# A change to a kernel

A Trainium2 kernel in raw Bass. Each change is traced through the code before it is run; then its result is given, and at the end why.

## The inputs

From the reference program:

~~~python
kernel_name = 'mk_xattn_ffn_d1_seqx_r4_8eb517'
~~~

The reference program's inputs, by name, type and shape:

~~~text
x: float32 [16, 256, 256]
ctx_1024: float32 [16, 256, 256]
L0_xattn_Wq1: float32 [256, 512]
L0_xattn_Wk1: float32 [256, 512]
L0_xattn_Wv1: float32 [256, 512]
L0_xattn_Wk2: float32 [256, 512]
L0_xattn_Wv2: float32 [256, 512]
L0_xattn_Wo: float32 [512, 256]
L0_xattn_bo: float32 [256]
L0_ffn_shared_w1: float32 [512, 256]
L0_ffn_shared_w2: float32 [256, 512]
L0_ffn_expert_w1: float32 [8, 512, 256]
L0_ffn_expert_w2: float32 [8, 256, 512]
L0_ffn_router_w: float32 [8, 256]
L0_ffn_ln_gamma: float32 [256]
L0_ffn_ln_beta: float32 [256]
~~~

## The kernel

This version passes the check below. Parts that the changes do not touch are left out, as marked.

~~~python
from contextlib import ExitStack
import concourse.bass as bass
from concourse import mybir
F32 = mybir.dt.float32
F16 = mybir.dt.float16
F32R = mybir.dt.float32r
I32 = mybir.dt.int32
U32 = mybir.dt.uint32
ALU = mybir.AluOpType
ACT = mybir.ActivationFunctionType
AX = mybir.AxisListType
P = 128
B, T, D = 16, 256, 256
HEADS, DH = 8, 64
INNER = HEADS * DH
KEYS = 2 * T
DC = D // P
IC = INNER // P
TB = T // P
KB = KEYS // P
UNITS = TB * HEADS
E, FW = 8, 512
FC = FW // P
EPS = 1e-5
QSCALE = DH ** -0.5
HSCALE = 16.0
RSCALE = 64.0
WSCALE = 64.0
TILES = B * TB
SLOTS = TILES + E - 1
RING = 8
# ... lines 32 to 38 stand in the diff
TAIL_AT = {3: OT0, 4: WO0, 6: OT1, 7: WO1, 10: HT, 13: UP0, 14: UP1}
DOWN_AT = 2
TAIL = 8
HT_AT = next(u for u in TAIL_AT if TAIL_AT[u] == HT)
# ... lines 43 to 52 stand in the diff
def xattn_ffn(nc, x, ctx_in, wq1, wk1, wv1, wk2, wv2, wo, bo, sw1, sw2, ew1, ew2, router_w, gamma, beta, out):
    rows = nc.dram_tensor("rows", [B * T, 2 * D], F32, kind="Internal").ap()
    with ExitStack() as ctx:
        def sb(name, shape, dt):
            return ctx.enter_context(nc.sbuf_tensor(name, shape, dt))
        def bank(name):
            return ctx.enter_context(nc.psum_tensor(name, [P, 512], F32))
        def sem(name):
            return ctx.enter_context(nc.semaphore(name))
        ident = sb("ident", [P, P], F32)
# ... lines 63 to 66 left out
        minus_half = sb("minus_half", [P, TB], F32)
# ... lines 68 to 74 left out
        up_scale = sb("up_scale", [P, E + 1, FC], F32)
# ... lines 76 to 79 left out
        bo_row = sb("bo_row", [P, D], F32)
        rw_hi = sb("rw_hi", [P, DC, E], F16)
        rw_lo = sb("rw_lo", [P, DC, E], F16)
        x_in = sb("x_in", [P, TB, D], F32)
        c_in = sb("c_in", [P, TB, D], F32)
        x1 = sb("x1", [P, TB, D], F32)
        st1 = sb("st1", [P, TB, 6], F32)
        mv1 = sb("mv1", [P, TB, 2], F32)
        ve1 = sb("ve1", [P, TB], F32)
        rs1 = sb("rs1", [P, TB], F32)
        neg_mean1 = sb("neg_mean1", [P, TB], F32)
# ... lines 91 to 100 stand in the diff
        w_abs = sb("w_abs", [P, FC], F32)
# ... lines 102 to 111 stand in the diff
        ot_hi = sb("ot_hi", [P, IC, P], F16)
        ot_lo = sb("ot_lo", [P, IC, P], F16)
        xb = sb("xb", [P, TB, D], F32)
        x2 = sb("x2", [P, TB, D], F32)
        st2 = sb("st2", [P, TB, 6], F32)
        mv2 = sb("mv2", [P, TB, 2], F32)
        ve2 = sb("ve2", [P, TB], F32)
        rs2 = sb("rs2", [P, TB], F32)
        neg_mean2 = sb("neg_mean2", [P, TB], F32)
        shift2 = sb("shift2", [P, TB], F32)
        row = sb("row", [P, TB, 2 * D], F32)
        ht = sb("ht", [P, DC, T], F32)
        ht_hi = sb("ht_hi", [P, DC, T], F16)
        ht_lo = sb("ht_lo", [P, DC, T], F16)
        logits = sb("logits", [P, TILES, E], F32)
        th = sb("th", [P, 2, T], F32)
        gate = [sb(f"gate{i}", [P, 2, T], F32) for i in range(2)]
        g_hi = sb("g_hi", [P, FC, T], F16)
# ... lines 130 to 137 stand in the diff
        const_ready = sem("const_ready")
        weights_in = [sem(f"weights_in{i}") for i in range(6)]
# ... lines 140 to 145 left out
        prep_free = sem("prep_free")
        rw_hi_ready = sem("rw_hi_ready")
        diag_ready = sem("diag_ready")
        x_loaded = sem("x_loaded")
        c_loaded = sem("c_loaded")
        stats1 = sem("stats1")
        var1 = sem("var1")
        ve1_ready = sem("ve1_ready")
        rs1_ready = sem("rs1_ready")
        shift1_ready = sem("shift1_ready")
        x1_ready = sem("x1_ready")
# ... lines 157 to 164 stand in the diff
        scale_ready = sem("scale_ready")
        half_ready = sem("half_ready")
        half_up_ready = sem("half_up_ready")
        sign_ready = sem("sign_ready")
        tern_ready = sem("tern_ready")
        tern_moved = sem("tern_moved")
# ... lines 171 to 179 stand in the diff
        t_full = sem("t_full")
        route_full = sem("route_full")
# ... lines 182 to 185 left out
        xr_loaded = sem("xr_loaded")
        xb_ready = sem("xb_ready")
# ... lines 188 to 190 left out
        ve2_ready = sem("ve2_ready")
        rs2_ready = sem("rs2_ready")
        shift2_ready = sem("shift2_ready")
        hn_ready = sem("hn_ready")
        h_hi_ready = sem("h_hi_ready")
        h_lo_ready = sem("h_lo_ready")
        th_ready = sem("th_ready")
        gate_ready = sem("gate_ready")
        gated = sem("gated")
        g_hi_ready = sem("g_hi_ready")
        g_lo_ready = sem("g_lo_ready")
        shared_ready = sem("shared_ready")
        r_ready = sem("r_ready")
        rows_stored = sem("rows_stored")
# ... lines 205 to 232 left out
        def at_least(eng, s, value):
            if isinstance(value, int) and value <= 0:
                return
            eng.wait_ge(s, value)
# ... lines 237 to 251 left out
        def is_static(b):
            return isinstance(b, int)
        def has_front(b):
            return not is_static(b) or b + 1 < B
        def has_attention(b):
            return not is_static(b) or 0 <= b < B
        def has_tail(b):
            return not is_static(b) or 1 <= b <= B
        def has_down(b):
            return not is_static(b) or b >= 2
        def units_of(b):
            return range(UNITS)
        def matrix_of(f):
            return 1 if is_static(f) and f == 0 else f + 2
        def split_product(o, pairs):
            terms = [t for (lh, ll, rh, rl) in pairs for t in ((lh, rh), (lh, rl), (ll, rh))]
            for n, (l, r) in enumerate(terms):
                mm = nc.tensor.matmul(o, l, r, start=(n == 0), stop=(n == len(terms) - 1))
            return mm
        x_v = x.rearrange("b (t p) d -> b p t d", p=P)
        c_v = ctx_in.rearrange("b (t p) d -> b p t d", p=P)
        rows_v = rows.rearrange("(b t p) d -> b p t d", p=P, t=TB)
        ew1_v = ew1.rearrange("e (c p) d -> e p c d", p=P)
        ew2_v = ew2.rearrange("e (c p) f -> e p c f", p=P)
        raw_up = w_raw[:, :].rearrange("p (c d) -> p c d", c=FC)
        raw_down = w_raw[:, :].rearrange("p (c f) -> p c f", c=DC)
        fb2 = [a[:, :].rearrange("p (c t) -> p c t", c=2) for a in FB]
        fb_heads = [a[:, :].rearrange("p (h d) -> p h d", h=HEADS) for a in FB]
# ... lines 280 to 287 stand in the diff
            return ap.rearrange(form).bitcast(F32)
        map_columns = TILES * 2 * SLOTS
# ... lines 290 to 296 stand in the diff
            room[1] -= n
            return room[0][:, room[1]:room[1] + n]
        scale_terms = piece(SLOTS * FC * E).rearrange("p (c a e) -> p c a e", a=SLOTS, c=FC)
        score_e, hot, exps, incl, counts, place = (piece(TILES * E).rearrange("p (t e) -> p t e", e=E) for _ in range(6))
        steps32 = piece(E * TILES).rearrange("p (e t) -> p e t", e=E)
# ... lines 302 to 310 left out
        p_hi, p_lo = (piece(TILES // 2).bitcast(F16) for _ in range(2))
        iota_lane = x_in[:, 0, 0:P]
        iota_tile = x_in[:, 0, P:P + SLOTS]
        iota_tiles128 = x_in[:, 1, 0:TILES]
        iota_tile1 = x_in[:, 1, 32:32 + TILES]
# ... lines 316 to 329 stand in the diff
        g_rows = [g_ring[:, i, :] for i in range(RING)]
        iota_expert = iota_lane[:, 0:E]
        e_htf = [ht[:, :, 0:P], ht[:, :, P:2 * P]]
        e_hth = [ht_hi[:, :, 0:P], ht_hi[:, :, P:2 * P]]
        e_htl = [ht_lo[:, :, 0:P], ht_lo[:, :, P:2 * P]]
# ... lines 335 to 342 stand in the diff
        @block.sync
        def _(sp):
            sp.dma_start(c_in[:, :, :], c_v[0]).then_inc(c_loaded, 16)
            sp.dma_start(x_in[:, :, :], x_v[0]).then_inc(x_loaded, 16)
# ... lines 347 to 349 left out
            sp.dma_start(raw_up, sw1.rearrange("(c p) d -> p c d", p=P)).then_inc(raw_loaded, 16)
            sp.dma_start(landing[5].rearrange("p (c n) -> p c n", c=IC),
                         wo.rearrange("(c p) n -> p c n", p=P)).then_inc(weights_in[5], 16)
            sp.dma_start(rw_raw, router_w).then_inc(rw_in, 16)
            sp.dma_start(bo_raw, bo.rearrange("(a n) -> a n", a=1)).then_inc(bo_in, 16)
# ... lines 355 to 396 stand in the diff
            g = nc.gpsimd
            g.memset(ident[:, :], 0.0).then_inc(const_ready, 1)
# ... lines 399 to 402 left out
            g.memset(minus_half[:, :], -0.5).then_inc(const_ready, 1)
# ... lines 404 to 409 left out
            def number_lines():
                pool.wait_ge(x1_ready, B)
                g.iota(iota_lane, [[1, P]], base=0, channel_multiplier=0,
                       allow_small_or_imprecise_dtypes=True).then_inc(iota_ready, 1)
                g.iota(iota_tile, [[1, SLOTS]], base=0, channel_multiplier=0,
                       allow_small_or_imprecise_dtypes=True).then_inc(iota_ready, 1)
                g.iota(iota_tiles128, [[P, TILES]], base=0, channel_multiplier=0,
                       allow_small_or_imprecise_dtypes=True).then_inc(iota_ready, 1)
                g.iota(iota_tile1, [[1, TILES]], base=1, channel_multiplier=0,
                       allow_small_or_imprecise_dtypes=True).then_inc(iota_ready, 1)
                g.iota(iota_down, [[-1, E]], base=E, channel_multiplier=0,
                       allow_small_or_imprecise_dtypes=True).then_inc(iota_ready, 1)
                g.iota(iota_p, [[1, 1]], base=0, channel_multiplier=1,
                       allow_small_or_imprecise_dtypes=True).then_inc(iota_ready, 1)
# ... lines 424 to 474 stand in the diff
            pool.wait_ge(table_ready, 1)
            def gather(a):
                if a >= RING:
                    pool.wait_ge(e_out, a - RING + 1)
                g.indirect_dma_start(out=g_rows[a % RING], out_offset=None, in_=rows,
                                     in_offset=bass.IndirectOffsetOnAxis(ap=slot_idx[:, a:a + 1], axis=0),
                                     bounds_check=B * T - 1, oob_is_err=False).then_inc(gathered[a % RING], 16)
            for a in range(RING):
                gather(a)
            for a in range(SLOTS):
                pool.wait_ge(e_out, a + 1)
                g.indirect_dma_start(out=out, out_offset=bass.IndirectOffsetOnAxis(ap=slot_idx[:, a:a + 1], axis=0),
                                     in_=e_res[a % OUTS], in_offset=None,
                                     bounds_check=B * T - 1, oob_is_err=False).then_inc(stored[a % OUTS], 16)
                if a + RING < SLOTS:
                    gather(a + RING)
            for i in range(OUTS):
                pool.wait_ge(stored[i], 16 * len(range(i, SLOTS, OUTS)))
        @block.scalar
        def _(act):
            a_ = nc.scalar.activation
# ... lines 496 to 510 left out
            def prep_act(j):
                if j == SHARED_UP:
                    ternary_move((prep_full, j + 1), E, False, tb16, prep_free)
                elif j == ROUTER_W:
                    act.wait_ge(prep_full, j + 1)
                    tbr = TBK[:, 0:DC * E].rearrange("p (c e) -> p c e", c=DC)
                    a_(rw_hi[:, :, :], tbr, ACT.Copy, scale=RSCALE).then_inc(rw_hi_ready, 1)
                elif j == BIAS:
                    act.wait_ge(prep_full, j + 1)
                    a_(bo_row[:, :], TBK[:, 0:D], ACT.Copy).then_inc(prep_free, 1)
                elif j == SHARED_DOWN:
                    ternary_move((prep_full, j + 1), E, True, tb16, prep_free)
                else:
                    act.wait_ge(prep_full, j + 1)
                    a_(shared_row[:, :], TBK[:, 0:D], ACT.Copy).then_inc(prep_free, 1)
                    act.wait_ge(gb_in, 32)
                    act.wait_ge(half_up_ready, 1)
            def front_hi(b, par, e, j):
                f, fp = b + 1, 1 - par
                k = (j + fp) % 2
                if j == QUANT:
                    ternary_move((f_full, f * FRONT + QUANT + 1), e, fp == 1, fb16[k], tern_moved)
                    return
                act.wait_ge(f_full, f * FRONT + j + 1)
                if j in (FC_CTX, FC_X):
                    lo = T if j == FC_CTX else 0
# ... lines 537 to 553 stand in the diff
                last.then_inc(done, 1)
            def normalise_front(b):
                act.wait_ge(shift1_ready, b + 2)
                at_least(act, f_hi, (b + 1) * SPLIT)
                normalise([x1[:, 0, :], x1[:, 1, :]], x_in, rs1, shift1, x1_ready)
            def layernorm_tail(b):
                t = b - 1
                act.wait_ge(shift2_ready, t + 1)
                at_least(act, rows_stored, t * 16)
                normalise([row[:, 0, D:2 * D], row[:, 1, D:2 * D]], x2, rs2, shift2, hn_ready)
            def gate_hi(b, n):
                t = b - 1
                act.wait_ge(gated, t * 2 + n + 1)
                a_(g_hi[:, 2 * n:2 * n + 2, :], gate[n][:, :, :], ACT.Copy).then_inc(g_hi_ready, 1)
            def row_sums(n, down):
                cols, width = (DC, FW) if down else (FC, D)
                if is_static(n) and n < 3:
                    act.wait_ge(*((raw_by_pool, n * 16) if n else (raw_loaded, 16)))
                else:
                    act.wait_ge(raw_loaded, (n - 1) * 16)
# ... lines 574 to 578 left out
            def tail_act(b, j):
# ... lines 580 to 584 left out
                elif j == HT:
# ... lines 586 to 590 left out
                    a_(ht_hi[:, :, :], ht[:, :, :], ACT.Copy).then_inc(h_hi_ready, 1)
# ... lines 592 to 597 left out
            def body(b, par, e):
                for u in units_of(b):
                    g = b * UNITS + u
                    if is_static(b) and b == B and u == HT_AT + 3:
                        act.wait_ge(dve_step, 2)
                        a_(exps, exps, ACT.Exp, scale=1.0 / RSCALE).then_inc(exps_ready, 1)
# ... lines 604 to 611 left out
                    if is_static(b) and b == -1 and u < 6:
                        weight_hi(u)
# ... lines 614 to 630 stand in the diff
                        tail_act(b, TAIL_AT[u - 1])
                    if has_front(b) and u == SUMS_AT and not (is_static(b) and b <= 0):
                        row_sums(matrix_of(b + 1), par == 0)
                    if has_front(b) and u == NORM_X_AT:
# ... lines 635 to 675 left out
        def _(dve):
# ... lines 677 to 745 left out
            def stats_front(b):
                f = b + 1
                dve.wait_ge(x_loaded, (f + 1) * 16)
                for i in range(TB):
                    v.bn_stats(st1[:, i, :], x_in[:, i, :]).then_inc(stats1, 1)
            def variance_front(b):
# ... lines 752 to 756 left out
                v.tensor_scalar(ve1[:, :], mv1[:, :, 1], EPS, None, ALU.add).then_inc(ve1_ready, 1)
                v.tensor_scalar(neg_mean1[:, :], mv1[:, :, 0], -1.0, None, ALU.mult).then_inc(ve1_ready, 1)
            def front_lo(b, par, j):
                f, fp = b + 1, 1 - par
# ... lines 761 to 764 left out
                dve.wait_ge(f_hi, f * SPLIT + n + 1)
                if j in (FC_CTX, FC_X):
                    lo = T if j == FC_CTX else 0
                    v.tensor_tensor(xt_lo[:, :, lo:lo + T], fb2[k], xt_hi[:, :, lo:lo + T], ALU.subtract)\
                        .then_inc(f_lo, 1)
                elif j in (V0, V1, V2, V3):
                    jb = {V0: 0, V1: 1, V2: 2, V3: 3}[j]
                    v.scalar_tensor_tensor(v_st[fp][:, 1, jb, :, 0:DH], fb_heads[k], 1.0 / WSCALE,
# ... lines 773 to 784 stand in the diff
                v.reciprocal(inv_sum[:, :], sums[:, 4 * k:4 * k + 4]).then_inc(inv_ready, 1)
                dve.wait_ge(inv_ready, n + 1)
                dst = o_sb[:, k // 2, (k % 2) * 4 * DH:(k % 2 + 1) * 4 * DH].rearrange("p (h d) -> p h d", h=4)
                v.tensor_tensor(dst, o4[:, :, 0:DH], inv_sum[:, :].unsqueeze(2).broadcast_to([P, 4, DH]), ALU.mult)\
                    .then_inc(normed, 1)
# ... lines 790 to 794 left out
            def tail_dve(b, j):
                t = b - 1
                if j in (OT0, OT1):
                    dve.wait_ge(ot_hi_ready, t * 2 + (j == OT1) + 1)
                    v.tensor_tensor(ot_lo[:, :, :], TBK[:, :].rearrange("p (c t) -> p c t", c=IC),
                                    ot_hi[:, :, :], ALU.subtract).then_inc(ot_lo_ready, 1)
                elif j in (WO0, WO1):
                    i = int(j == WO1)
                    dve.wait_ge(t_full, t * TAIL + j + 1)
                    if i == 0:
                        dve.wait_ge(xb_ready, t + 1)
# ... lines 806 to 912 left out
            def body(b, par, e):
                for u in units_of(b):
# ... lines 915 to 919 left out
                    if is_static(b) and b == B and u == 14:
                        count_tokens()
                    if is_static(b) and b == B + 1 and u == 1:
# ... lines 923 to 930 stand in the diff
                        tail_dve(b - 1, DOWN)
                    if has_front(b) and u - 1 in FRONT_AT:
# ... lines 933 to 946 stand in the diff
                        if u == 1:
                            variance_front(b)
# ... lines 949 to 959 left out
            def split_lo(a, s):
                dve.wait_ge(e_ht_hi, a + 1)
                v.tensor_tensor(e_htl[s], e_htf[s], e_hth[s], ALU.subtract).then_inc(e_ht_lo, 1)
            def gate_up(a, s):
                dve.wait_ge(e_up_full, a + 1)
                sc = tile_scale[:, bass.ds(a, 1), :].rearrange("p a c -> p (a c)")
                v.tensor_tensor(e_up[s].rearrange("p (c t) -> p c t", c=FC),
                                PT[s][:, :].rearrange("p (c t) -> p c t", c=FC),
                                spread(sc, [P, FC, P], 2), ALU.mult).then_inc(e_u, 1)
# ... lines 969 to 1003 left out
        def _(pe):
# ... lines 1005 to 1029 left out
            def front_job(b, par, j):
# ... lines 1031 to 1041 left out
                if j in (FC_CTX, FC_X):
                    if j == FC_X:
                        pe.wait_ge(x1_ready, f + 1)
                    src = c_in if j == FC_CTX else x1
# ... lines 1046 to 1049 left out
                elif j in (V0, V1, V2, V3):
                    jb = {V0: 0, V1: 1, V2: 2, V3: 3}[j]
# ... lines 1052 to 1062 left out
                else:
                    cols = slice((j - K0) * P, (j - K0 + 1) * P)
                    for n, w in enumerate((WK1, WK2)):
                        last = split_product(fb2[k][:, n, :], [(w_hi[:, w, c, cols], w_lo[:, w, c, cols],
# ... lines 1067 to 1103 stand in the diff
                mm(S[0][:, 0:TILES * E], below16[:, :], hot16, start=True, stop=True)
                mm(S[1][:, 0:TILES * E], ones16[:, :], hot16, start=True, stop=True).then_inc(ranks_ready, 1)
            def route(src):
                for i in range(TB):
                    tok = slice(i * P, (i + 1) * P)
# ... lines 1109 to 1112 left out
            def tail_job(b, j):
# ... lines 1114 to 1119 left out
                if j in (OT0, OT1):
                    i = int(j == OT1)
                    pe.wait_ge(normed, t * 4 + 2 * i + 2)
# ... lines 1123 to 1141 left out
                elif j in (UP0, UP1):
                    if j == UP0:
                        pe.wait_ge(h_lo_ready, t + 1)
# ... lines 1145 to 1150 left out
                else:
                    pe.wait_ge(g_lo_ready, t * 2 + 2)
                    for i in range(TB):
                        tok = slice(i * P, (i + 1) * P)
                        for c in range(FC):
# ... lines 1156 to 1180 stand in the diff
                        tail_job(b - 1, DOWN)
                    if is_static(b) and b == B and u == HT_AT + 1:
                        pe.wait_ge(h_lo_ready, B)
                        route(FB[0]).then_inc(route_full, 1)
                    if is_static(b) and b == B and u == 13:
                        ranks()
                    if is_static(b) and b <= 0 and u in PREP_AT[b]:
# ... lines 1188 to 1195 stand in the diff
                for i in range(TILES):
                    last = mm(TBK[:, n * 2 * SLOTS:(n + 1) * 2 * SLOTS].rearrange("p (g a) -> p g a", g=2),
                              lane_hot[:, i, :], m[:, i, :, :], start=(i == 0), stop=(i == TILES - 1))
# ... lines 1199 to 1258 left out
~~~

## The check

Each version is built for the chip and then run in the instruction-level simulator with its race detector on. The run must end, and the outputs must be finite and agree with the reference within bounds. A version can fail by a data race, a semaphore race, a deadlock, NaN or inf, wrong values, a read of memory that it has not written, or a refusal by the build. The simulator fills memory that was never written with NaN and refuses most reads of bytes that still belong to an earlier tile.

## Change 1, to the kernel above

~~~diff
--- before.py
+++ after.py
@@ -32,7 +32,7 @@
 OUTS = 4
 ABSENT = 8192
 FC_CTX, V2, FC_X, V3, Q0, Q1, K0, K1, K2, K3, V0, QUANT, V1 = range(13)
-FRONT_AT = {0: FC_CTX, 2: V2, 3: FC_X, 5: V3, 6: Q0, 8: Q1, 9: K0, 10: K1, 11: K2, 12: K3, 13: V0, 14: QUANT, 15: V1}
+FRONT_AT = {2: FC_CTX, 4: V2, 5: FC_X, 6: V3, 7: Q0, 8: Q1, 9: K0, 10: K1, 11: K2, 12: K3, 13: V0, 14: QUANT, 15: V1}
 FRONT = 13
 SPLIT = 12
 OT0, WO0, OT1, WO1, HT, UP0, UP1, DOWN = range(8)
@@ -43,10 +43,15 @@
 LATE = (99,)
 NORM_X_AT = 2
 NORM_H_AT = 9
-GATE_HI_AT = {14: 0}
+GATE_HI_AT = {15: 0}
 SUMS_AT = 1
 QUANTISE_AT = {4: 0, 7: 1, 10: 2}
 SHARED_Q = 2
+NU = B * UNITS
+LAG = 4
+PT_RING = 6
+PROBS_RING = 3
+HL_RING = 4
 ROUTER_W, BIAS, SHARED_UP, SHARED_DOWN, SHARED_ROW = range(5)
 PREP_AT = {-1: {6: ROUTER_W, 7: BIAS, 8: SHARED_UP}, 0: {4: SHARED_DOWN, 6: SHARED_ROW}}
 PREP = 5
@@ -91,10 +96,8 @@
         shift1 = sb("shift1", [P, TB], F32)
         xt_hi = sb("xt_hi", [P, DC, KEYS], F16)
         xt_lo = sb("xt_lo", [P, DC, KEYS], F16)
-        q_stage = [sb(f"q_stage{i}", [P, 2, 2, T], F16) for i in range(2)]
-        k_stage = [sb(f"k_stage{i}", [P, 2, KEYS], F16) for i in range(3)]
-        q_st = [sb(f"q_st{i}", [P, HEADS, 2, T], F16) for i in range(2)]
-        k_st = [sb(f"k_st{i}", [P, HEADS, KEYS], F16) for i in range(2)]
+        q_st = sb("q_st", [P, 2, 2, IC, T], F16)
+        k_st = [sb(f"k_st{i}", [P, 2, IC, KEYS], F16) for i in range(2)]
         v_st = [sb(f"v_st{i}", [P, 2, KB, HEADS, DH], F16) for i in range(2)]
         pause = sb("pause", [P, 1], F32)
         w_raw = sb("w_raw", [P, 1024], F32)
@@ -102,10 +105,10 @@
         w_half = sb("w_half", [P, 2, FC], F32)
         above = sb("above", [P, 1024], F16)
         under = sb("under", [P, 1024], F16)
-        probs = [sb(f"probs{i}", [P, KEYS], F32) for i in range(2)]
+        probs = [sb(f"probs{i}", [P, KEYS], F32) for i in range(PROBS_RING)]
         neg_max = sb("neg_max", [P, 4], F32)
-        pt_hi = [sb(f"pt_hi{i}", [P, KB, P], F16) for i in range(2)]
-        pt_lo = [sb(f"pt_lo{i}", [P, KB, P], F16) for i in range(2)]
+        p_split = [sb(f"p_split{i}", [P, 2, KEYS], F16) for i in range(HL_RING)]
+        pt = sb("pt", [P, PT_RING, 2 * KB, P], F16)
         sums = sb("sums", [P, UNITS], F32)
         inv_sum = sb("inv_sum", [P, 4], F32)
         o_sb = sb("o_sb", [P, TB, INNER], F32)
@@ -130,8 +133,8 @@
         g_lo = sb("g_lo", [P, FC, T], F16)
         rw_raw = gate[0][0:E, 0, :]
         bo_raw = gate[1][0:1, 0, :]
-        S = [bank("S0"), bank("S1")]
-        PT = [bank("PT0"), bank("PT1")]
+        S = [bank(f"S{i}") for i in range(4)]
+        PT = S[2:4]
         O = bank("O")
         FB = [bank("FB0"), bank("FB1")]
         TBK = bank("TBK")
@@ -157,8 +160,6 @@
         f_full = sem("f_full")
         f_hi = sem("f_hi")
         f_lo = sem("f_lo")
-        q_stacked = [sem("q_stacked0"), sem("q_stacked1")]
-        k_stacked = [sem(f"k_stacked{i}") for i in range(IC)]
         raw_loaded = sem("raw_loaded")
         raw_by_pool = sem("raw_by_pool")
         abs_ready = sem("abs_ready")
@@ -171,9 +172,9 @@
         scores_ready = sem("scores_ready")
         max_ready = sem("max_ready")
         probs_ready = sem("probs_ready")
-        pt_ready = sem("pt_ready")
-        pt_hi_ready = sem("pt_hi_ready")
-        pt_lo_ready = sem("pt_lo_ready")
+        p_hi_ready = sem("p_hi_ready")
+        p_lo_ready = sem("p_lo_ready")
+        pt_in = [sem(f"pt_in{i}") for i in range(PT_RING)]
         pv_done = sem("pv_done")
         inv_ready = sem("inv_ready")
         normed = sem("normed")
@@ -280,8 +281,8 @@
         fb16 = [a[:, :].bitcast(F16) for a in FB]
         tb16 = TBK[:, :].bitcast(F16)
         tb2 = TBK[:, :].rearrange("p (c t) -> p c t", c=2)
-        landing = [k_st[0][:, 0:4, :], k_st[0][:, 4:8, :], k_st[1][:, 0:4, :], k_st[1][:, 4:8, :],
-                   q_st[1][:, 0:4, :, :].rearrange("p h a t -> p h (a t)"), q_st[1][:, 4:8, :, :].rearrange("p h a t -> p h (a t)")]
+        landing = [k_st[0][:, 0, :, :], k_st[0][:, 1, :, :], k_st[1][:, 0, :, :], k_st[1][:, 1, :, :],
+                   v_st[1][:, 0, :, :, :].rearrange("p k h d -> p k (h d)"), v_st[1][:, 1, :, :, :].rearrange("p k h d -> p k (h d)")]
         landing = [a.rearrange("p a b -> p (a b)").bitcast(F32) for a in landing]
         diag = row[:, 0, 0:2 * P].rearrange("p (c t) -> p c t", c=DC)
         def as_floats(ap, form):
@@ -290,7 +291,7 @@
         spare = [as_floats(v_st[1][:, :, :, :, :], "p a b h t -> p (a b h t)"),
                  as_floats(v_st[0][:, :, :, :, :], "p a b h t -> p (a b h t)")[:, map_columns // 2:],
                  above[:, :].bitcast(F32), under[:, :].bitcast(F32)]
-        spare += [as_floats(a[:, :, :, :], "p c k t -> p (c k t)") for a in q_stage]
+        spare += [as_floats(a[:, :, :], "p a k -> p (a k)") for a in p_split[0:2]]
         spare = [[a, a.shape[1]] for a in spare]
         def piece(n):
             room = next(a for a in spare if a[1] >= n)
@@ -316,14 +317,14 @@
         iota_down = x_in[:, 1, 64:64 + E]
         iota_p = x_in[:, 1, 96:97]
         ones32 = x_in[:, 1, 128:128 + TILES]
-        lane_hot = q_st[0][:, :, :, :].rearrange("p a h t -> p (a h t)").rearrange("p (t l) -> p t l", l=P)
+        lane_hot = pt[:, 0:4, :, :].rearrange("p r k t -> p (r k) t")
         tile_hot = w_raw[:, :].bitcast(F16)[:, 0:TILES * SLOTS].rearrange("p (t a) -> p t a", a=SLOTS)
-        map_ids = q_st[1][:, :, :, :].rearrange("p a h t -> p (a h t)")[:, 0:TILES * 2 * SLOTS]\
+        map_ids = q_st[:, :, :, :, :].rearrange("p i a c t -> p (i a c t)")[:, 0:TILES * 2 * SLOTS]\
             .rearrange("p (t g a) -> p t g a", g=2, a=SLOTS)
         map_probs = v_st[0][:, :, :, :, :].rearrange("p a b h t -> p (a b h t)")[:, 0:TILES * 2 * SLOTS]\
             .rearrange("p (t g a) -> p t g a", g=2, a=SLOTS)
-        diag_all = k_st[1][:, :, :].rearrange("p a b -> p (a b)").bitcast(F32)
-        row_scales = k_st[0][:, :, :].rearrange("p a b -> p (a b)").bitcast(F32)\
+        diag_all = k_st[1][:, :, :, :].rearrange("p a b c -> p (a b c)").bitcast(F32)
+        row_scales = k_st[0][:, :, :, :].rearrange("p a b c -> p (a b c)").bitcast(F32)\
             .rearrange("p (e d) -> p e d", e=E)
         g_ring = w_split[:, :, :, :, :].rearrange("p a n c m -> p (a n c m)").bitcast(F32)[:, 0:RING * 2 * D]\
             .rearrange("p (r d) -> p r d", r=RING)
@@ -335,8 +336,8 @@
         e_up = [x1[:, 0:2, :].rearrange("p a b -> p (a b)"), x2[:, 0:2, :].rearrange("p a b -> p (a b)")]
         e_tanh = [xb[:, :, :].rearrange("p a b -> p (a b)"), c_in[:, :, :].rearrange("p a b -> p (a b)")]
         e_gate = [o_sb[:, 0, :], o_sb[:, 1, :]]
-        e_gh = [k_stage[0][:, 0, :], k_stage[0][:, 1, :]]
-        e_gl = [k_stage[1][:, 0, :], k_stage[1][:, 1, :]]
+        e_gh = [pt[:, 4, 0:4, :].rearrange("p k t -> p (k t)"), pt[:, 4, 4:8, :].rearrange("p k t -> p (k t)")]
+        e_gl = [pt[:, 5, 0:4, :].rearrange("p k t -> p (k t)"), pt[:, 5, 4:8, :].rearrange("p k t -> p (k t)")]
         e_yv = [w_raw[:, 0:D], w_raw[:, D:2 * D]]
         OE = [O[:, 0:D], FB[1][:, 0:D]]
         e_res = [row[:, i // 2, (i % 2) * D:(i % 2 + 1) * D] for i in range(OUTS)]
@@ -355,42 +356,39 @@
             sp.dma_start(gb[:, 0, :], gamma.rearrange("(c p) -> p c", p=P), allow_slow_non_contiguous=True).then_inc(gb_in, 16)
             sp.dma_start(gb[:, 1, :], beta.rearrange("(c p) -> p c", p=P), allow_slow_non_contiguous=True).then_inc(gb_in, 16)
             sp.dma_start(xb[:, :, :], x_v[0]).then_inc(xr_loaded, 16)
+            def raw_load(f):
+                sp.wait_ge(tern_ready, f + SHARED_Q)
+                e, down = f // 2, f % 2 == 1
+                sp.dma_start(raw_down if down else raw_up, (ew2_v if down else ew1_v)[e]).then_inc(raw_loaded, 16)
+            def turn_probs(g):
+                sp.wait_ge(p_lo_ready, g + 1)
+                if g >= PT_RING:
+                    sp.wait_ge(pv_done, g - PT_RING + 1)
+                sp.dma_start(pt[:, g % PT_RING, :, :], p_split[g % HL_RING][:, :, :].rearrange("p a k -> p (a k)"),
+                             transpose=True).then_inc(pt_in[g % PT_RING], 16)
             def body(b, par, e):
                 f, t, fp = b + 1, b - 1, 1 - par
-                if has_front(b) and not (is_static(b) and b == -1):
-                    at_least(sp, tern_ready, f + SHARED_Q)
-                    src = (ew1_v if fp == 0 else ew2_v)[bass.ds(e, 1)].rearrange("e p c d -> p (e c) d")
-                    sp.dma_start(raw_up if fp == 0 else raw_down, src).then_inc(raw_loaded, 16)
-                if has_front(b):
-                    if not is_static(b) or f + 1 < B:
-                        nb = bass.ds(f + 1, 1)
-                        sp.wait_ge(f_full, f * FRONT + FC_CTX + 1)
-                        sp.dma_start(c_in[:, :, :], c_v[nb].rearrange("b p t d -> p (b t) d")).then_inc(c_loaded, 16)
-                        sp.wait_ge(x1_ready, f + 1)
-                        sp.dma_start(x_in[:, :, :], x_v[nb].rearrange("b p t d -> p (b t) d")).then_inc(x_loaded, 16)
-                if has_down(b):
-                    sp.wait_ge(r_ready, b - 1)
-                    sp.dma_start(rows_v[bass.ds(b - 2, 1)].rearrange("b p t d -> p (b t) d"), row[:, :, :])\
-                        .then_inc(rows_stored, 16)
-                if has_front(b):
-                    for s in range(2):
-                        sp.wait_ge(f_lo, f * SPLIT + Q0 + s + 1)
-                        for odd in range(2):
-                            for half in range(2):
-                                sp.dma_start(q_st[fp][half * DH:(half + 1) * DH, 4 * s + odd:4 * s + odd + 3:2, :, :],
-                                             q_stage[s][odd * DH:(odd + 1) * DH, :, :, :]).then_inc(q_stacked[s], 16)
-                    for c in range(IC):
-                        sp.wait_ge(f_lo, f * SPLIT + K0 + c + 1)
-                        for odd in range(2):
-                            for half in range(2):
-                                sp.dma_start(k_st[fp][half * DH:(half + 1) * DH, 2 * c + odd, :],
-                                             k_stage[c % 3][odd * DH:(odd + 1) * DH, half, :])\
-                                    .then_inc(k_stacked[c], 16)
-                if has_tail(b):
-                    if not is_static(b) or t + 1 < B:
+                for u in units_of(b):
+                    g = b * UNITS + u
+                    if b == 0 and u == 4:
+                        raw_load(1)
+                    if u == 13 and 2 <= b + 2 < B:
+                        raw_load(b + 2)
+                    if has_front(b) and f + 1 < B:
+                        if u == 4:
+                            sp.wait_ge(f_full, f * FRONT + FC_CTX + 1)
+                            sp.dma_start(c_in[:, :, :], c_v[f + 1]).then_inc(c_loaded, 16)
+                        if u == 4:
+                            sp.wait_ge(x1_ready, f + 1)
+                            sp.dma_start(x_in[:, :, :], x_v[f + 1]).then_inc(x_loaded, 16)
+                    if has_down(b) and u == 5:
+                        sp.wait_ge(r_ready, b - 1)
+                        sp.dma_start(rows_v[b - 2], row[:, :, :]).then_inc(rows_stored, 16)
+                    if has_tail(b) and t + 1 < B and u == 9:
                         sp.wait_ge(x2_ready, t * 2 + 2)
-                        sp.dma_start(xb[:, :, :], x_v[bass.ds(t + 1, 1)].rearrange("b p t d -> p (b t) d"))\
-                            .then_inc(xr_loaded, 16)
+                        sp.dma_start(xb[:, :, :], x_v[t + 1]).then_inc(xr_loaded, 16)
+                    if 0 <= g - 1 < NU:
+                        turn_probs(g - 1)
             slots(sp, body)
         @block.gpsimd
         def _(pool):
@@ -424,51 +422,65 @@
                 g.memset(ones32, 1.0).then_inc(iota_ready, 1)
                 pool.wait_ge(f_lo, B * SPLIT)
                 g.memset(g_ring, 0.0).then_inc(zeroed, 1)
+            def ternary(n):
+                pool.wait_ge(sign_ready, n * 2 + 2)
+                g.tensor_tensor(above[:, :], above[:, :], under[:, :], ALU.subtract).then_inc(tern_ready, 1)
+            def split_probs(n):
+                pool.wait_ge(p_hi_ready, n + 1)
+                g.tensor_tensor(p_split[n % HL_RING][:, 1, :], probs[n % PROBS_RING][:, :], p_split[n % HL_RING][:, 0, :],
+                                ALU.subtract).then_inc(p_lo_ready, 1)
+            def gate_scale(t, j):
+                pool.wait_ge(gate_ready, t * 2 + j + 1)
+                sc = up_scale[:, E, 2 * j:2 * j + 2].unsqueeze(2).broadcast_to([P, 2, T])
+                g.tensor_tensor(gate[j][:, :, :], gate[j][:, :, :], sc, ALU.mult).then_inc(gated, 1)
+            def gate_rest(t, j):
+                pool.wait_ge(g_hi_ready, t * 2 + j + 1)
+                g.tensor_tensor(g_lo[:, 2 * j:2 * j + 2, :], gate[j][:, :, :], g_hi[:, 2 * j:2 * j + 2, :],
+                                ALU.subtract).then_inc(g_lo_ready, 1)
             def body(b, par, e):
                 f, t, fp = b + 1, b - 1, 1 - par
-                if has_front(b):
-                    pool.wait_ge(ve1_ready, f * 2 + 2)
-                    g.tensor_tensor(rs1[:, :], ve1[:, :], minus_half[:, :], ALU.pow).then_inc(rs1_ready, 1)
-                    pool.wait_ge(rs1_ready, f + 1)
-                    g.tensor_tensor(shift1[:, :], neg_mean1[:, :], rs1[:, :], ALU.mult).then_inc(shift1_ready, 1)
-                def ternary():
-                    n = matrix_of(f)
-                    pool.wait_ge(sign_ready, n * 2 + 2)
-                    g.tensor_tensor(above[:, :], above[:, :], under[:, :], ALU.subtract).then_inc(tern_ready, 1)
-                if is_static(b) and b == -1:
-                    pool.wait_ge(tern_ready, 1)
-                    g.dma_start(out=raw_up, in_=ew1_v[0]).then_inc(raw_by_pool, 16)
-                if has_front(b) and not has_tail(b):
-                    ternary()
-                if is_static(b) and b == -1:
-                    pool.wait_ge(tern_ready, 2)
-                    g.dma_start(out=raw_down, in_=sw2.rearrange("(c p) f -> p c f", p=P)).then_inc(raw_by_pool, 16)
-                if has_down(b):
-                    pool.wait_ge(shared_ready, b - 1)
-                    g.tensor_tensor(row[:, :, 0:D], row[:, :, 0:D], x2[:, :, :], ALU.add).then_inc(r_ready, 1)
-                if is_static(b) and b == B:
-                    number_lines()
-                if has_tail(b):
-                    pool.wait_ge(xr_loaded, (t + 1) * 16)
-                    if is_static(b) and b == 1:
-                        pool.wait_ge(prep_free, PREP)
-                    g.tensor_tensor(xb[:, :, :], xb[:, :, :], bo_row[:, :].unsqueeze(1).broadcast_to([P, TB, D]),
-                                    ALU.add).then_inc(xb_ready, 1)
-                    pool.wait_ge(ve2_ready, t * 2 + 2)
-                    g.tensor_tensor(rs2[:, :], ve2[:, :], minus_half[:, :], ALU.pow).then_inc(rs2_ready, 1)
-                    pool.wait_ge(rs2_ready, t + 1)
-                    g.tensor_tensor(shift2[:, :], neg_mean2[:, :], rs2[:, :], ALU.mult).then_inc(shift2_ready, 1)
-                    pool.wait_ge(h_hi_ready, t + 1)
-                    g.tensor_tensor(ht_lo[:, :, :], ht[:, :, :], ht_hi[:, :, :], ALU.subtract).then_inc(h_lo_ready, 1)
-                    if has_front(b):
-                        ternary()
-                    for j in range(2):
-                        pool.wait_ge(gate_ready, t * 2 + j + 1)
-                        sc = up_scale[:, E, 2 * j:2 * j + 2].unsqueeze(2).broadcast_to([P, 2, T])
-                        g.tensor_tensor(gate[j][:, :, :], gate[j][:, :, :], sc, ALU.mult).then_inc(gated, 1)
-                        pool.wait_ge(g_hi_ready, t * 2 + j + 1)
-                        g.tensor_tensor(g_lo[:, 2 * j:2 * j + 2, :], gate[j][:, :, :], g_hi[:, 2 * j:2 * j + 2, :],
-                                        ALU.subtract).then_inc(g_lo_ready, 1)
+                for u in units_of(b):
+                    n = b * UNITS + u
+                    if has_down(b) and u < 2:
+                        gate_rest(b - 2, u)
+                    if has_front(b) and u == 2:
+                        pool.wait_ge(ve1_ready, f * 2 + 2)
+                        g.tensor_tensor(rs1[:, :], ve1[:, :], minus_half[:, :], ALU.pow).then_inc(rs1_ready, 1)
+                        pool.wait_ge(rs1_ready, f + 1)
+                        g.tensor_tensor(shift1[:, :], neg_mean1[:, :], rs1[:, :], ALU.mult).then_inc(shift1_ready, 1)
+                    if b == -1 and u == 3:
+                        pool.wait_ge(tern_ready, 1)
+                        g.dma_start(out=raw_up, in_=ew1_v[0]).then_inc(raw_by_pool, 16)
+                        ternary(1)
+                        pool.wait_ge(tern_ready, 2)
+                        g.dma_start(out=raw_down, in_=sw2.rearrange("(c p) f -> p c f", p=P)).then_inc(raw_by_pool, 16)
+                    if has_tail(b) and u == 3:
+                        pool.wait_ge(xr_loaded, (t + 1) * 16)
+                        if b == 1:
+                            pool.wait_ge(prep_free, PREP)
+                        g.tensor_tensor(xb[:, :, :], xb[:, :, :], bo_row[:, :].unsqueeze(1).broadcast_to([P, TB, D]),
+                                        ALU.add).then_inc(xb_ready, 1)
+                    if has_down(b) and u == 4:
+                        pool.wait_ge(shared_ready, b - 1)
+                        g.tensor_tensor(row[:, :, 0:D], row[:, :, 0:D], x2[:, :, :], ALU.add).then_inc(r_ready, 1)
+                    if b == B and u == 5:
+                        number_lines()
+                    if has_tail(b) and u == 9:
+                        pool.wait_ge(ve2_ready, t * 2 + 2)
+                        g.tensor_tensor(rs2[:, :], ve2[:, :], minus_half[:, :], ALU.pow).then_inc(rs2_ready, 1)
+                        pool.wait_ge(rs2_ready, t + 1)
+                        g.tensor_tensor(shift2[:, :], neg_mean2[:, :], rs2[:, :], ALU.mult).then_inc(shift2_ready, 1)
+                    if has_front(b) and b >= 1 and u == 11:
+                        ternary(matrix_of(f))
+                    if has_tail(b) and u == 12:
+                        pool.wait_ge(h_hi_ready, t + 1)
+                        g.tensor_tensor(ht_lo[:, :, :], ht[:, :, :], ht_hi[:, :, :], ALU.subtract).then_inc(h_lo_ready, 1)
+                    if b == 0 and u == 13:
+                        ternary(matrix_of(f))
+                    if has_tail(b) and u >= 14:
+                        gate_scale(t, u - 14)
+                    if 0 <= n - 1 < NU:
+                        split_probs(n - 1)
             slots(pool, body)
             pool.wait_ge(rows_stored, 16 * B)
             pool.wait_ge(zeroed, 1)
@@ -537,17 +549,14 @@
                     a_(xt_hi[:, :, lo:lo + T], fb2[k], ACT.Copy).then_inc(f_hi, 1)
                 elif j in (V0, V1, V2, V3):
                     jb = {V0: 0, V1: 1, V2: 2, V3: 3}[j]
+                    if j == V2 and f >= 2:
+                        act.wait_ge(pv_done, (f - 1) * UNITS)
                     a_(v_st[fp][:, 0, jb, :, 0:DH], fb_heads[k], ACT.Copy, scale=1.0 / WSCALE).then_inc(f_hi, 1)
                 elif j in (Q0, Q1):
-                    at_least(act, q_stacked[j - Q0], f * 64)
-                    a_(q_stage[j - Q0][:, :, 0, :], fb2[k], ACT.Copy, scale=1.0 / WSCALE).then_inc(f_hi, 1)
+                    s = 2 * (j - Q0)
+                    a_(q_st[:, fp, 0, s:s + 2, :], fb2[k], ACT.Copy, scale=1.0 / WSCALE).then_inc(f_hi, 1)
                 else:
-                    c = j - K0
-                    if c == 3:
-                        act.wait_ge(k_stacked[0], f * 64 + 64)
-                    else:
-                        at_least(act, k_stacked[3 if c == 0 else c], f * 64)
-                    a_(k_stage[c % 3][:, 0, :], FB[k][:, :], ACT.Copy, scale=1.0 / WSCALE).then_inc(f_hi, 1)
+                    a_(k_st[fp][:, 0, j - K0, :], FB[k][:, :], ACT.Copy, scale=1.0 / WSCALE).then_inc(f_hi, 1)
             def normalise(dst, src, rs, shift, done):
                 for i in range(TB):
                     last = a_(dst[i], src[:, i, :], ACT.Identity, bias=shift[:, i:i + 1], scale=rs[:, i:i + 1])
@@ -614,17 +623,11 @@
                     if is_static(b) and b <= 0:
                         for n in {(-1, 5): (0,), (-1, 10): (1,), (0, 1): (2,), (0, 6): (3,)}.get((b, u), ()):
                             row_sums(n, n > 1)
-                    if (has_attention(b) and not (is_static(b) and b == 0 and u == 0)) or (is_static(b) and b == B and u == 0):
-                        act.wait_ge(pt_ready, g)
-                        if not (is_static(b) and b == 0 and u < 3):
-                            act.wait_ge(pv_done, g - 2)
-                        a_(pt_hi[(u + 1) % 2][:, :, :], PT[(u + 1) % 2][:, :].rearrange("p (k i) -> p k i", k=KB),
-                           ACT.Copy).then_inc(pt_hi_ready, 1)
                     if has_attention(b):
                         act.wait_ge(max_ready, g + 1)
-                        if not (is_static(b) and b == 0 and u < 2):
-                            act.wait_ge(pt_ready, g - 1)
-                        a_(probs[u % 2][:, :], S[u % 2][:, :], ACT.Exp, bias=neg_max[:, u % 4:u % 4 + 1],
+                        if g >= PROBS_RING:
+                            act.wait_ge(p_lo_ready, g - PROBS_RING + 1)
+                        a_(probs[g % PROBS_RING][:, :], S[u % 4][:, :], ACT.Exp, bias=neg_max[:, u % 4:u % 4 + 1],
                            accum_out=sums[:, u:u + 1])\
                             .then_inc(probs_ready, 1)
                     if has_tail(b) and TAIL_AT.get(u - 1) in LATE:
@@ -773,12 +776,18 @@
                                            v_st[fp][:, 0, jb, :, 0:DH], ALU.mult, ALU.subtract).then_inc(f_lo, 1)
                 elif j in (Q0, Q1):
                     s = j - Q0
-                    v.scalar_tensor_tensor(q_stage[s][:, :, 1, :], fb2[k], 1.0 / WSCALE, q_stage[s][:, :, 0, :],
+                    v.scalar_tensor_tensor(q_st[:, fp, 1, 2 * s:2 * s + 2, :], fb2[k], 1.0 / WSCALE,
+                                           q_st[:, fp, 0, 2 * s:2 * s + 2, :], ALU.mult, ALU.subtract).then_inc(f_lo, 1)
+                else:
+                    c = j - K0
+                    v.scalar_tensor_tensor(k_st[fp][:, 1, c, :], FB[k][:, :], 1.0 / WSCALE, k_st[fp][:, 0, c, :],
                                            ALU.mult, ALU.subtract).then_inc(f_lo, 1)
-                else:
-                    s = (j - K0) % 3
-                    v.scalar_tensor_tensor(k_stage[s][:, 1, :], FB[k][:, :], 1.0 / WSCALE, k_stage[s][:, 0, :],
-                                           ALU.mult, ALU.subtract).then_inc(f_lo, 1)
+            def round_probs(g):
+                dve.wait_ge(probs_ready, g + 1)
+                if g >= HL_RING:
+                    old = g - HL_RING
+                    dve.wait_ge(pt_in[old % PT_RING], 16 * (old // PT_RING + 1))
+                v.tensor_copy(p_split[g % HL_RING][:, 0, :], probs[g % PROBS_RING][:, :]).then_inc(p_hi_ready, 1)
             def normalise_heads(n, k):
                 o4 = O[:, (k % 2) * 4 * DH:(k % 2 + 1) * 4 * DH].rearrange("p (h d) -> p h d", h=4)
                 dve.wait_ge(pv_done, (n + 1) * 4)
@@ -923,8 +932,13 @@
                         place_tokens()
                     if has_attention(b):
                         dve.wait_ge(scores_ready, g + 1)
-                        v.tensor_reduce(neg_max[:, u % 4:u % 4 + 1], S[u % 2][:, :], AX.X, ALU.max, negate=True)\
+                        v.tensor_reduce(neg_max[:, u % 4:u % 4 + 1], S[u % 4][:, :], AX.X, ALU.max, negate=True)\
                             .then_inc(max_ready, 1)
+                    group = b * 4 + u // 4 - 2
+                    if u % 4 == 0 and 0 <= group < 4 * B:
+                        normalise_heads(group, group % 4)
+                    if 0 <= g - 1 < NU:
+                        round_probs(g - 1)
                     if has_tail(b) and TAIL_AT.get(u - 1, LATE[0]) not in LATE:
                         tail_dve(b, TAIL_AT[u - 1])
                     if has_down(b) and u == DOWN_AT + 1:
@@ -933,14 +947,6 @@
                         front_lo(b, par, FRONT_AT[u - 1])
                     if has_attention(b) and u == 0:
                         front_lo(b - 1, 1 - par, V1)
-                    if (has_attention(b) and not (is_static(b) and b == 0 and u == 0)) or (is_static(b) and b == B and u == 0):
-                        s = (u + 1) % 2
-                        dve.wait_ge(pt_hi_ready, g)
-                        v.tensor_tensor(pt_lo[s][:, :, :], PT[s][:, :].rearrange("p (k i) -> p k i", k=KB),
-                                        pt_hi[s][:, :, :], ALU.subtract).then_inc(pt_lo_ready, 1)
-                    if u % 4 == 1 and ((has_attention(b) and not (is_static(b) and b == 0 and u == 1)) or
-                                       (is_static(b) and b == B and u == 1)):
-                        normalise_heads(b * 4 + u // 4 - 1, (u // 4 - 1) % 4)
                     if has_front(b):
                         if u == 0:
                             stats_front(b)
@@ -1067,37 +1073,34 @@
                                                                 xt_hi[:, c, n * T:(n + 1) * T], xt_lo[:, c, n * T:(n + 1) * T])
                                                             for c in range(DC)])
                 last.then_inc(f_full, 1)
-            def scores(b, par, u):
-                g = b * UNITS + u
-                ib, h = u // HEADS, u % HEADS
+            def scores(g):
+                b, u = g // UNITS, g % UNITS
+                par, c, ib = b % 2, (u // 2) % IC, u // HEADS
+                if ib == 0:
+                    pe.wait_ge(f_lo, b * SPLIT + K0 + c + 1)
+                if g >= 4:
+                    pe.wait_ge(probs_ready, g - 2)
+                tok = slice(ib * P, (ib + 1) * P)
+                for n, (ql, kl) in enumerate(((0, 0), (0, 1), (1, 0))):
+                    for odd in range(2):
+                        rows_ = slice(odd * DH, (odd + 1) * DH)
+                        last = mm(S[(u + odd) % 4][:, :], q_st[rows_, par, ql, c, tok], k_st[par][rows_, kl, c, :],
+                                  start=(n == 0), stop=(n == 2))
+                        if n == 2:
+                            last.then_inc(scores_ready, 1)
+            def weigh_values(g):
+                u, par = g % UNITS, (g // UNITS) % 2
+                h, r = u % HEADS, g % PT_RING
                 if u == 0:
-                    for s in range(2):
-                        pe.wait_ge(q_stacked[s], (b + 1) * 64)
-                    for c in range(IC):
-                        pe.wait_ge(k_stacked[c], (b + 1) * 64)
-                if not (is_static(b) and b == 0 and u < 2):
-                    pe.wait_ge(probs_ready, g - 1)
-                for k in range(2):
-                    last = mm(S[u % 2][:, :], q_st[par][:, h, k, ib * P:(ib + 1) * P], k_st[par][:, h, :],
-                              start=(k == 0), stop=(k == 1))
-                last.then_inc(scores_ready, 1)
-            def transpose_probs(g, s, ring):
-                pe.wait_ge(probs_ready, g + 1)
-                if ring:
-                    pe.wait_ge(pt_lo_ready, g - 1)
-                for k in range(KB):
-                    last = nc.tensor.transpose(PT[s][:, k * P:(k + 1) * P], probs[s][:, k * P:(k + 1) * P], ident[:, :])
-                last.then_inc(pt_ready, 1)
-            def weigh_values(g, u, par, group, ring):
-                h = u % HEADS
-                if u % 4 == 0 and ring:
-                    pe.wait_ge(normed, group)
-                pe.wait_ge(pt_lo_ready, g + 1)
+                    pe.wait_ge(f_lo, (g // UNITS + 1) * SPLIT)
+                if u % 4 == 0 and g >= 4:
+                    pe.wait_ge(normed, g // 4)
+                pe.wait_ge(pt_in[r], 16 * (g // PT_RING + 1))
                 o1 = O[:, h * DH:(h + 1) * DH]
                 for jb in range(KB):
-                    mm(o1, pt_hi[u % 2][:, jb, :], v_st[par][:, 0, jb, h, :], start=(jb == 0), stop=False)
-                    mm(o1, pt_hi[u % 2][:, jb, :], v_st[par][:, 1, jb, h, :], start=False, stop=False)
-                    last = mm(o1, pt_lo[u % 2][:, jb, :], v_st[par][:, 0, jb, h, :], start=False, stop=(jb == KB - 1))
+                    mm(o1, pt[:, r, jb, :], v_st[par][:, 0, jb, h, :], start=(jb == 0), stop=False)
+                    mm(o1, pt[:, r, jb, :], v_st[par][:, 1, jb, h, :], start=False, stop=False)
+                    last = mm(o1, pt[:, r, KB + jb, :], v_st[par][:, 0, jb, h, :], start=False, stop=(jb == KB - 1))
                 last.then_inc(pv_done, 1)
             def ranks():
                 pe.wait_ge(onehot_ready, 1)
@@ -1156,25 +1159,13 @@
                             mm(tb2[:, i, :], g_hi[:, c, tok], down16[:, E, c, :], start=(c == 0), stop=False)
                             last = mm(tb2[:, i, :], g_lo[:, c, tok], down16[:, E, c, :], start=False, stop=(c == FC - 1))
                 last.then_inc(t_full, 1)
-            def values(b, par, u):
-                last = is_static(b) and b == B
-                if (has_attention(b) and not (is_static(b) and b == 0 and u < 2)) or (last and u < 2):
-                    g, pu = b * UNITS + u, (u - 2) % UNITS
-                    pp = par if u >= 2 else 1 - par
-                    weigh_values(g - 2, pu, pp, b * 4 + (u - 2) // 4, not (is_static(b) and g - 2 < 4))
             def body(b, par, e):
-                last_slot = is_static(b) and b == B
                 for u in units_of(b):
                     g = b * UNITS + u
-                    if (has_attention(b) and not (is_static(b) and b == 0 and u == 0)) or (last_slot and u == 0):
-                        transpose_probs(g - 1, (u + 1) % 2, not (is_static(b) and g - 1 < 2))
-                    late = u % 4 == 2
-                    if not late:
-                        values(b, par, u)
-                    if u + 1 < UNITS and has_attention(b):
-                        scores(b, par, u + 1)
-                    elif u + 1 == UNITS and (not is_static(b) or b + 1 < B):
-                        scores(b + 1, 1 - par, 0)
+                    if u % 2 == 0 and 0 <= g + 2 < NU:
+                        scores(g + 2)
+                    if u % 4 and 0 <= g - LAG < NU:
+                        weigh_values(g - LAG)
                     if has_tail(b) and u in TAIL_AT:
                         tail_job(b, TAIL_AT[u])
                     if has_down(b) and u == DOWN_AT:
@@ -1188,8 +1179,8 @@
                         prep_job(PREP_AT[b][u])
                     if has_front(b) and u in FRONT_AT:
                         front_job(b, par, FRONT_AT[u])
-                    if late:
-                        values(b, par, u)
+                    if u % 4 == 0 and 0 <= g - LAG < NU:
+                        weigh_values(g - LAG)
             slots(pe, body)
             pe.wait_ge(maps_ready, 4)
             for n, m in enumerate((map_ids, map_probs)):
~~~

### Trace

1. Hunks in order.
- `FRONT_AT` moves FC_CTX, V2, FC_X, V3 and Q0 to slots 2, 4, 5, 6, 7. `GATE_HI_AT` becomes 15. Constants NU=256, LAG=4 and rings 6, 3, 4 appear.
- SBUF: the stage buffers go. `q_st` is one [P,2,2,4,256] tensor, `k_st` is [P,2,4,512] twice, `probs` has 3, `p_split` 4, and `pt` is [P,6,8,128].
- PSUM: S has 4 banks, and PT aliases S[2:4].
- Semaphores: the stacked and `pt_*_ready` ones go. `p_hi_ready`, `p_lo_ready` and `pt_in[6]` come.
- Views: `landing`, `spare`, `lane_hot`, `map_ids`, `diag_all`, `row_scales`, `e_gh` and `e_gl` are moved.
- SP: per-unit loads, plus transposing DMAs. Pool: per-unit work, plus the low half of the probabilities.
- ACT: direct q/k writes, V2 wait, exp ring. DVE: direct low parts, `round_probs`, earlier-placed `normalise_heads`.
- PE: head pairs on 64-row tiles, values four slots late.

2. Space. Removed in bytes per partition: q_stage 4096, k_stage 6144, q_st 8192, old pt 4096, together 22528. Added: probs 2048, p_split 8192, pt 12288, together 22528. The net is zero. PSUM: S 4, O 1, FB 2, TBK 1 make eight banks, as before.

3. Views. `k_st[0][:, 0, :, :]` holds 2048 fp16, hence 1024 fp32, and a landing weight of 2×512 fits. The v_st[1] halves also hold 2048 fp16. `lane_hot` takes 4×8=32 rows of 128, and TILES is 32. `map_ids` needs 32·2·39=2496 of 4096. Each `p_split` gives 512 fp32, the same as a q_stage did. All sizes close.

4. Scores: are the right heads multiplied? For u=0 c=0, odd 0 uses partitions 0-63 and odd 1 uses 64-127; u=8 gives (4)%4=0 with ib=1. Q0 fills chunks 0-1 and Q1 chunks 2-3. Terms hi·hi, hi·lo and lo·hi are all present. The two row tiles write different banks, S[u%4] and S[(u+1)%4], which is what the Trainium skill's PSUM page demands of row tiles. Each bank gets its own start.

5. Reuse of S: `pe.wait_ge(probs_ready, g - 2)`. At g=4 that is 2, so exps 0 and 1 have left S0 and S1, the two banks written. At g=254, 252 exps are done and banks 2 and 3 last held 250 and 251. `neg_max` has four columns and is covered by the same chain.

6. Inputs to scores: `b * SPLIT + K0 + c + 1`. K0=6, so c=0 waits for 7 low parts, the seventh being K0. The scores for the next batch begin at slot 14, while DVE makes that low part at slot 10. Q is counted earlier. The `q_st[fp]` and `k_st[fp]` rewrites follow a PE `f_full` issued after the last score of batch b-1, and matmuls complete in program order.

7. v_st reuse. The last value product of batch b-1 is at PE slot 3 of body b; V2 is at slot 4. `act.wait_ge(pv_done, (f - 1) * UNITS)` is b·16 with f=b+1, exactly all earlier units. f=1 writes v_st[1], only a landing place by then.

8. Probability ring. ACT at g waits for `p_lo_ready` g-2, so unit g-3 has been split; the Pool waited for DVE's rounding of it. `round_probs(g)` waits for `pt_in[old % 6]` at 16·(old//6+1), so p_split[g%4] has been read. The DMA waits for `p_lo_ready` g+1, and Pool's own wait covers the high half. At g=6 the DMA waits for pv_done 1, meaning pt slot 0 was consumed. Can two DMAs share a count? pt_in[0] gets its second DMA only after unit 0's product, which waited for 16. Every `pt_in` semaphore has one in flight.

9. The transpose. Input is [128,1024] fp16, output [P,8,128]; blocks 0-3 are high and 4-7 low, matching `pt[:, r, KB + jb, :]`. It is a 2-byte type, goes to SBUF and is issued from SP. The DMA page warns of two transposing streams; only SP transposes here. Whether the builder takes this three-dimensional output in this order is not printed.

10. Deadlock. ACT slot g needs Pool slot g-2 finished. Pool slot 12 needs h_hi (ACT slot 11), slot 14 needs the gate from UP0 at PE 13, and slots 0-1 of the next body need g_hi, the first from ACT slot 15. SP slot 4 needs x1 from ACT slot 2, slot 5 needs r from Pool slot 4, and slot 9 needs x2 from DVE slot 8. DVE slot 4n+8 needs product 4n+3, at PE slot 4n+7. PE slot 4m+4 needs group m-1, normalised on DVE slot 4m+4 before anything that needs that product. Nothing closes a circle.

11. Raw weights. `raw_load(1)` waits for tern_ready 3. `raw_load(b + 2)` waits for b+4; Pool raises that at slot 11, or 13 at b=0, and SP asks at slot 13. The loads cover f=1 to 15 once each. The DVE part that makes the shared ternaries is left out.

12. Pool reorder. Before, the add reading x2 (`row[:, :, 0:D], x2`) stood in front of the xb add; now xb is at u=3 and the row add at u=4. DVE's WO0 waits for t_full and `xb_ready, t + 1`, then rewrites x2. Earlier xb_ready implied the x2 read was over; now it does not. DVE slot 5 also waits for exp 4, which implies only Pool slot 2. Without a wait for r_ready in the lines after `dve.wait_ge(xb_ready, t + 1)`, x2 would be raced. Those lines are left out, so this stays open.

13. O and o_sb. Group m writes O after `normed` m, so the DVE read of group m-1 is over. OT0 at slot 3 needs normed 4t+2, reached at slot 12 of the body before; OT1 at slot 6 needs 4t+4, reached at slot 4.

14. The bodies use `pt_in[g % PT_RING]` and `b == 0`, so b must be an integer; `slots` is left out.

15. Weighing. The printed ring counts, banks and sizes all agree. The riskiest new access is the DMA write into `pt`, closed by `sp.wait_ge(pv_done, g - PT_RING + 1)`. The strongest remaining doubt is the x2 read of step 12, which would be a data race if no unseen wait guards it. The forecast is a pass, with that race as the main alternative.

Verdict before the run: it passes the check (chance of passing: 60 in 100).

### Result

The version passed the check. It also gave the right result on a Trainium2 chip.

## Why change 1 passed

A near version failed with a data race:

~~~text
RaceCondition: Single-core race (core 0)
WRITE(v_st0) without proper synchronization with prior op READ(v_st0) which is PE instruction #509, but this WRITE is only synchronized with PE instructions through #500.
Prior Instruction I-8984 :  PE Matmult out=[dt.float32@O_set+448:[[512, 128], [1, 64]]] in=[dt.float16@v_st0_set+1472:[[4096, 128], [1, 64]], dt.float16@pt_set+3840:[[6144, 128], [1, 128]]] start_tensor_calc=False stop_tensor_calc=False tile_size=(128, 128) tile_position=(0, 0) 
[cut]
~~~

From that version to this one:

~~~diff
--- before.py
+++ after.py
@@ -33,5 +33,5 @@
 ABSENT = 8192
 FC_CTX, V2, FC_X, V3, Q0, Q1, K0, K1, K2, K3, V0, QUANT, V1 = range(13)
-FRONT_AT = {0: FC_CTX, 2: V2, 3: FC_X, 5: V3, 6: Q0, 8: Q1, 9: K0, 10: K1, 11: K2, 12: K3, 13: V0, 14: QUANT, 15: V1}
+FRONT_AT = {2: FC_CTX, 4: V2, 5: FC_X, 6: V3, 7: Q0, 8: Q1, 9: K0, 10: K1, 11: K2, 12: K3, 13: V0, 14: QUANT, 15: V1}
 FRONT = 13
 SPLIT = 12
@@ -376,5 +376,5 @@
                         raw_load(b + 2)
                     if has_front(b) and f + 1 < B:
-                        if u == 2:
+                        if u == 4:
                             sp.wait_ge(f_full, f * FRONT + FC_CTX + 1)
                             sp.dma_start(c_in[:, :, :], c_v[f + 1]).then_inc(c_loaded, 16)
@@ -550,4 +550,6 @@
                 elif j in (V0, V1, V2, V3):
                     jb = {V0: 0, V1: 1, V2: 2, V3: 3}[j]
+                    if j == V2 and f >= 2:
+                        act.wait_ge(pv_done, (f - 1) * UNITS)
                     a_(v_st[fp][:, 0, jb, :, 0:DH], fb_heads[k], ACT.Copy, scale=1.0 / WSCALE).then_inc(f_hi, 1)
                 elif j in (Q0, Q1):
~~~

The weakest place is the reuse of `v_st`. With LAG = 4, unit 15 of batch b-1 is weighed at PE slot 3 of body b. The next front writes the same buffer, since b+1 and b-1 share a parity.

In the near version `FRONT_AT` had `2: V2`. The V2 job was therefore issued before unit 15's product, and its `f_full` could not cover that product. No `pv_done` wait stood before the ACT copy.

The message fits. `O_set+448` is head 7. `v_st0_set+1472` is 2·512 + 448: high plane, jb = 2, head 7. `pt_set+3840` is 3·1024 + 6·128: ring slot 3, block KB + 2. Unit 15 has 15 % 6 = 3 and reads `v_st[0]`. V2 writes jb = 2. The message does not name the writer; it is likely the ACT V2 copy of f = 2.

Here `4: V2` puts the job after slot 3. The Trainium skill's TensorE page says matmuls complete in program order, so `f_full` already covers the product. `act.wait_ge(pv_done, (f - 1) * UNITS)` asks for 16 at f = 2, exactly batch 0's units. By the code either change alone orders this pair; each alone is not run. The rule comes from the message: a write must be synchronised with the earlier read.

The trace in hindsight. The forecast was right. Step 7 decided it: product at PE slot 3, V2 at slot 4, and a wait of b·16. Recounted, these hold, as do the 22528 bytes each way, the scores waits, the ring counts and `tern_ready` b+4. Step 15 named the write into `pt` as riskiest, while the near version broke at `v_st`, which step 7 had closed. Step 9 left the three-dimensional transpose output open; build, check and chip run settle it. Step 12 rested on left-out lines; the race detector reported no race on x2, but the guarding line remains unseen. Step 11 left the shared ternaries unseen, and step 14 left out `slots`; the pass settles both for this version.

To carry over. When a compute consumer is moved several slots later in a software pipeline, find the slot of its last read of each double buffer, and check that the next writer's wait counts, directly or through a chain of other engines' waits, an increment attached to that read's instruction or to a later compute instruction or drain of its engine.
